# A change to a kernel

A Trainium2 kernel in raw Bass. Each change is traced through the code before it is run; then its result is given, and at the end why.

## The inputs

From the reference program:

~~~python
kernel_name = 'mk_sandwich_d2_jaxref_r8_80c9d9'
~~~

The reference program's inputs, by name, type and shape:

~~~text
L0_attn_x: float32 [4, 1024, 128]
L0_attn_w_q: float32 [128, 1024]
L0_attn_w_k: float32 [128, 1024]
L0_attn_w_v: float32 [128, 1024]
L0_attn_w_u: float32 [1024, 128]
L0_attn_b_u: float32 [128]
L0_ffn_gate_w: float32 [128, 8]
L0_ffn_gate_b: float32 [8]
L0_ffn_rw1: float32 [8, 128, 256]
L0_ffn_rb1: float32 [8, 256]
L0_ffn_rw2: float32 [8, 128, 256]
L0_ffn_rb2: float32 [8, 256]
L0_ffn_rw3: float32 [8, 256, 128]
L0_ffn_rb3: float32 [8, 128]
L0_ffn_sw1: float32 [2, 128, 256]
L0_ffn_sb1: float32 [2, 256]
L0_ffn_sw2: float32 [2, 128, 256]
L0_ffn_sb2: float32 [2, 256]
L0_ffn_sw3: float32 [2, 256, 128]
L0_ffn_sb3: float32 [2, 128]
L1_attn_norm1_w: float32 [128]
L1_attn_norm2_w: float32 [128]
L1_attn_g_wq: float32 [128, 128]
L1_attn_g_kv_down: float32 [128, 32]
L1_attn_g_k_up: float32 [32, 32]
L1_attn_g_v_up: float32 [32, 32]
L1_attn_g_wo: float32 [128, 128]
L1_attn_l_wq: float32 [128, 128]
L1_attn_l_wk: float32 [128, 32]
L1_attn_l_wv: float32 [128, 32]
L1_attn_l_wo: float32 [128, 128]
L1_ffn_norm_gamma: float32 [128]
L1_ffn_slot_norm_gamma: float32 [128]
L1_ffn_slot_embeds: float32 [8, 64, 128]
L1_ffn_w1: float32 [8, 128, 512]
L1_ffn_b1: float32 [8, 512]
L1_ffn_w2: float32 [8, 512, 128]
L1_ffn_b2: float32 [8, 128]
~~~

## The kernel

This version passes the check below. Parts that the changes do not touch are left out, as marked.

~~~python
import numpy as np
import concourse.bass as bass
from concourse import mybir
from contextlib import ExitStack
F32 = mybir.dt.float32
F32R = mybir.dt.float32r
BF16 = mybir.dt.bfloat16
U32 = mybir.dt.uint32
I32 = mybir.dt.int32
ALU = mybir.AluOpType
ACT = mybir.ActivationFunctionType
AX = mybir.AxisListType
ds = bass.ds
P = 128
BATCH, SEQ, D = 4, 1024, 128
NB = SEQ // P
NBLK = BATCH * NB
HALF = 512
# ... lines 19 to 31 left out
def layernorm_parts(dve, chain, x_of, out_of, t, count, half=0.5):
    def statistics(blks):
        for blk in blks:
# ... lines 35 to 48 left out
        for blk in blks:
# ... lines 50 to 54 left out
def layernorm(*args):
    for part in layernorm_parts(*args):
        part()
# ... lines 58 to 60 left out
class NormTiles:
    def __init__(self, ctx, nc, name):
        sb = lambda n, shape: ctx.enter_context(nc.sbuf_tensor(f"{name}_{n}", shape, F32))
        sem = lambda n: ctx.enter_context(nc.semaphore(f"{name}_{n}"))
# ... lines 65 to 68 left out
A_HEADS, A_HD = 16, 64
PAIRS = A_HEADS // 2
ALL_PAIRS = BATCH * PAIRS
HALVES = 2 * BATCH
KEYS_SCALE = 1.0 / A_HD
A_UNITS = [[(0, 0, 0, 512)], [(1, 0, 128, 384)], [(2, 0, 256, 256), (3, 256, 384, 128)],
           *([(j, 0, 0, 512)] for j in range(5)), [(5, 0, 128, 384)], [(6, 0, 256, 256), (7, 256, 384, 128)]]
UNITS_A_PAIR = len(A_UNITS)
# ... lines 77 to 80 left out
CUTS_UP_TO = [sum(len(diagonals(v)) for v in range(u + 1)) for u in range(UNITS_A_PAIR)]
ADD_HALVES = 7
adds_of = lambda u: 2 if u == ADD_HALVES else len(A_UNITS[u])
ADDS_UP_TO = [sum(adds_of(v) for v in range(u + 1) if v not in FIRST_OF_CHUNK) for u in range(UNITS_A_PAIR)]
CUTS, ADDS = CUTS_UP_TO[-1], ADDS_UP_TO[-1]
IN_RING = [u for u in range(UNITS_A_PAIR) if u not in FIRST_OF_CHUNK]
RING = 4
MAX_UNITS = [[(0, 0, 0, 128), (1, 128, 0, 256)], [(2, 0, 0, 384)], [(3, 0, 0, 512)], [(4, 0, 0, 512)],
             [(5, 0, 0, 512)], [(4, 0, 512, 128), (5, 128, 512, 256)], [(6, 0, 0, 512)], [(6, 0, 512, 384)],
# ... lines 90 to 120 stand in the diff
        def sb(name, shape, dt=F32):
            return ctx.enter_context(nc.sbuf_tensor("a_" + name, shape, dt))
        def pb(name, shape):
            return ctx.enter_context(nc.psum_tensor("a_" + name, shape, F32))
        def sem(name):
            sems.append(nc.alloc_semaphore(name="a_" + name))
# ... lines 127 to 129 left out
        w_u = sb("w_u", [P, PAIRS, D])
        b_u = sb("b_u", [P, D])
        x_norm = sb("x_norm", [P, NB, D])
        y = x_norm
# ... lines 134 to 139 left out
        v_half = [sb(f"v{i}", [P, NB, HALF]) for i in range(2)]
        first = [sb(f"first{c}", [P, 2, HALF]) for c in range(2)]
        ring = [sb(f"ring{i}", [P, 2, HALF]) for i in range(RING)]
        outT = sb("outT", [P, OUT_SLOTS, SEQ])
# ... lines 144 to 154 left out
        mx_ps = pb("mx", [P, 2, HALF])
        o_ps = pb("o_ps", [P, HALF])
        p_ps = pb("p_ps", [P, HALF])
        offset = norm.gap
        raw = outT
# ... lines 160 to 163 left out
        qk_done, qk_hi_done, qk_lo_done = sem("qk_done"), sem("qk_hi_done"), sem("qk_lo_done")
        v_done, v_kept = sem("v_done"), sem("v_kept")
        scored, exp_done, cut, added = sem("scored"), sem("exp_done"), sem("cut"), sem("added")
        maxed, max_read, max_ready = sem("maxed"), sem("max_read"), sem("max_ready")
        turned, shift_kept = sem("turned"), sem("shift_kept")
        pv_done, o_kept = sem("pv_done"), sem("o_kept")
        summed, sums_kept = sem("summed"), sem("sums_kept")
        inv_ready, out_kept = sem("inv_ready"), sem("out_kept")
        y_done, y_kept = sem("y_done"), sem("y_kept")
        offset_ready, y_normed, x_normed, residual_done = (sem(n) for n in (
            "offset_ready", "y_normed", "x_normed", "residual_done"))
        rows_of = lambda h: slice(h * A_HD, (h + 1) * A_HD)
# ... lines 176 to 179 left out
        with nc.Block() as block:
            @block.sync
            def _(sp):
                def fetch(batches, signal):
                    src = g.inputs["L0_attn_x"][batches[0]:batches[-1] + 1].rearrange("b (t p) n -> p (b t) n", p=P)
                    sp.dma_start(g.x[:, batches[0] * NB:(batches[-1] + 1) * NB, :], src).then_inc(signal, 16)
# ... lines 186 to 189 left out
                sp.dma_start(w_u[:], g.inputs["L0_attn_w_u"].rearrange("(t p) n -> p t n", p=P)).then_inc(x_loaded, 16)
                sp.dma_start(b_u[:], g.inputs["L0_attn_b_u"].partition_broadcast(P)).then_inc(x_loaded, 16)
            @block.scalar
            def _(act):
                act.activation(ident_r[:], g.ident[:], ACT.Copy)
                act.wait_ge(loaded, 3 * 16)
                for n in range(3):
                    act.activation(w_hl[:, 2 * n, :], raw[:, n, :], ACT.Copy).then_inc(split_hi, 1)
# ... lines 198 to 208 left out
            def _(dve):
                dve.wait_ge(first_x_loaded, 16)
                layernorm(dve, Chain(dve, norm.chain), lambda blk: g.x[:, blk, :], lambda blk: x_norm[:, blk, :], norm, 0)
# ... lines 212 to 216 left out
        with nc.Block() as block:
            @block.gpsimd
            def _(pool):
                def cut_diagonals(n, u):
                    for i, off in enumerate(diagonals(u)):
                        block_on_diagonal = probs_of(n, u)[:, :, off:off + P]
                        pool.wait_ge(exp_done, n * UNITS_A_PAIR + u + 1)
                        pool.affine_select(block_on_diagonal, block_on_diagonal, pattern=[[0, 2], [1, P]],
                                           compare_op=ALU.is_ge, fill=0.0, base=0, channel_multiplier=-1).then_inc(cut, 1)
                def add_up(n, u, part=None):
# ... lines 227 to 229 left out
                    if part is None:
                        pieces = [(slice(0, 2), off, q, w) for _, off, q, w in A_UNITS[u]]
                    else:
                        before += part
                        pieces = [(slice(part, part + 1), off, q, w) for _, off, q, w in A_UNITS[u]]
                    for i, (h, off, q, w) in enumerate(pieces):
                        pool.wait_ge(exp_done, n * UNITS_A_PAIR + u + 1)
                        pool.wait_ge(pv_done, n * UNITS_A_PAIR + FIRST_OF_CHUNK[c] + 1)
# ... lines 238 to 242 left out
                def scale_output(n, c):
                    out = outT[:, n % OUT_SLOTS, c * HALF:(c + 1) * HALF]
# ... lines 245 to 247 left out
                def root_and_offset(count):
                    if count % 2 == 0:
                        pool.wait_ge(x_normed, count)
                    elif count > 1:
                        pool.wait_ge(y_normed, count - 1)
# ... lines 253 to 256 left out
                for n in range(ALL_PAIRS):
                    for u in range(UNITS_A_PAIR):
# ... lines 259 to 273 left out
                        if (u == 3 and n % PAIRS == 3 and n // PAIRS + 1 < BATCH
                                or u == 2 and n % PAIRS == 2 and n > PAIRS):
                            root_and_offset(normed)
                            normed += 1
                add_up(ALL_PAIRS - 1, 9)
                for c in range(2):
                    scale_output(ALL_PAIRS - 1, c)
                inverse_root(pool, norm, g.minus_half[:, 0:NB], normed)
                assert normed == 2 * BATCH - 1
            @block.tensor
            def _(pe):
                shared = [None]
                def take_shared(user, count):
                    if shared[0]:
# ... lines 288 to 294 stand in the diff
                    cols = slice(half * HALF, (half + 1) * HALF)
                    w_hi, w_lo = (w_hl[:, 2 * qk + part, m % PAIRS * P:(m % PAIRS + 1) * P] for part in range(2))
                    todo = split_passes((w_hi, w_lo), (xT_hi[b % 2][:, cols], xT_lo[b % 2][:, cols]))
# ... lines 298 to 311 stand in the diff
                    if b:
                        pe.wait_ge(x_normed, 2 * (b - 1) + c + 1)
                    else:
                        pe.wait_ge(norm.chain, NORM_STEPS)
                    for t in range(4):
                        last = pe.transpose(p_ps[:, t * P:(t + 1) * P], x_norm[:, c * 4 + t, :], g.ident[:])
                    last.then_inc(xT_done, 1)
                def output(b, t):
                    take_shared(y_kept, 4 * b + t + 1)
                    pe.wait_ge(out_kept, 2 * PAIRS * (b + 1))
# ... lines 322 to 333 stand in the diff
                    last.then_inc(summed, 1)
                def maxima(m, k):
                    if m or k:
                        pe.wait_ge(max_read, m * MAXES + k)
                    if k == 0:
# ... lines 339 to 348 stand in the diff
                    for i, off, key, w in MAX_UNITS[k]:
                        for h in range(2):
                            last = pe.matmul(mx_ps[:, h, off:off + w], q_hi[m % 2][rows_of(h), i * P:(i + 1) * P],
                                             k_hi[m % 2][rows_of(h), key:key + w], start=True, stop=True)
                    last.then_inc(maxed, 1)
                def turn_maxima(m, c):
                    pe.wait_ge(max_ready, 2 * m + c + 1)
                    for t in range(4):
                        last = pe.matmul(mx_ps[:, 0, t * P:(t + 1) * P], spread[:, t, :], ident_r[:],
                                         start=True, stop=True)
                    last.then_inc(turned, 1)
                def score(n, u):
                    c = chunk_of(u)
                    if n * UNITS_A_PAIR + u >= 2:
                        pe.wait_ge(exp_done, n * UNITS_A_PAIR + u - 1)
# ... lines 364 to 369 left out
                    for j, off, first_q, w in A_UNITS[u]:
# ... lines 371 to 373 left out
                        todo = [(k[:, keys], q[:, cols]), (k[:, keys], ql[:, cols]), (kl[:, keys], q[:, cols]),
                                (minus_one[:], shift[c][:, in_chunk])]
                        for i, (a, r) in enumerate(todo):
                            for h in range(2):
                                last = pe.matmul(out[:, h, off:off + w], a[rows_of(h)], r[rows_of(h)],
                                                 start=i == 0, stop=i == len(todo) - 1)
                    last.then_inc(scored, 1)
                def weigh(n, u):
                    c = chunk_of(u)
                    pe.wait_ge(exp_done, n * UNITS_A_PAIR + u + 1)
                    pe.wait_ge(cut, n * CUTS + CUTS_UP_TO[u])
                    if u == 0 and n % 4 == 0:
                        pe.wait_ge(v_kept, NB * (n // 4) + NB)
                    if u in FIRST_OF_CHUNK and 2 * n + c:
                        pe.wait_ge(o_kept, 2 * n + c)
                    for j, off, first_q, w in A_UNITS[u]:
                        for h in range(2):
                            head = (n % 4 * 2 + h) * A_HD
                            last = pe.matmul(o_ps[rows_of(h), first_q:first_q + w],
                                             v_half[n // 4 % 2][:, j, head:head + A_HD],
# ... lines 394 to 440 stand in the diff
                def keep_shift(m, c):
                    act.wait_ge(turned, 2 * m + c + 1)
                    act.activation(shift[c][:], mx_ps[:, 0, :], ACT.Copy).then_inc(shift_kept, 1)
                def keep_output(n, c):
                    act.wait_ge(pv_done, n * UNITS_A_PAIR + LAST_OF_CHUNK[c] + 1)
                    act.activation(outT[:, n % OUT_SLOTS, c * HALF:(c + 1) * HALF], o_ps[:], ACT.Copy).then_inc(o_kept, 1)
                def keep_sums(n, c):
                    act.wait_ge(summed, 2 * n + c + 1)
                    if n:
                        act.wait_ge(out_kept, 2 * (n - 1) + c + 1)
                    act.activation(row_inv[c][:], mx_ps[:, 1, :], ACT.Copy).then_inc(sums_kept, 1)
                def exponentials(n, u):
                    act.wait_ge(scored, n * UNITS_A_PAIR + u + 1)
                    if u in FIRST_OF_CHUNK:
                        if n:
                            act.wait_ge(summed, 2 * (n - 1) + chunk_of(u) + 1)
                    elif n * len(IN_RING) + IN_RING.index(u) >= RING:
                        was_n, was_i = divmod(n * len(IN_RING) + IN_RING.index(u) - RING, len(IN_RING))
                        act.wait_ge(pv_done, was_n * UNITS_A_PAIR + IN_RING[was_i] + 1)
                        act.wait_ge(added, was_n * ADDS + ADDS_UP_TO[IN_RING[was_i]])
                    w = width_of(u)
                    act.activation(probs_of(n, u)[:, :, 0:w], st_ps[u % 2][:, :, 0:w], ACT.Exp).then_inc(exp_done, 1)
                def normalize_blocks(out, x, done, root, start):
                    act.wait_ge(offset_ready, root)
                    for blk in range(start, start + 4):
                        last = act.activation(out[:, blk, :], x[:, blk, :], ACT.Identity, scale=norm.rstd[:, blk:blk + 1],
                                              bias=offset[:, blk:blk + 1])
# ... lines 468 to 508 stand in the diff
                        ins = dve.scalar_tensor_tensor(k_lo[m % 2][:, cols], p_ps[:], KEYS_SCALE,
                                                       k_hi[m % 2][:, cols].bitcast(F32), ALU.mult, ALU.subtract)
                    else:
                        ins = dve.tensor_tensor(q_lo[m % 2][:, cols], p_ps[:], q_hi[m % 2][:, cols].bitcast(F32),
                                                ALU.subtract)
                    ins.then_inc(qk_lo_done, 1)
                def low_input(b, c):
                    cols = slice(c * HALF, (c + 1) * HALF)
                    dve.wait_ge(xT_hi_done, 2 * b + c + 1)
                    dve.tensor_tensor(xT_lo[b % 2][:, cols], p_ps[:], xT_hi[b % 2][:, cols].bitcast(F32),
                                      ALU.subtract).then_inc(xT_lo_done, 1)
                def read_maxima(m, k):
                    dve.wait_ge(maxed, m * MAXES + k + 1)
                    if k in PARTIAL:
                        i = MAX_UNITS[k][0][0]
                        last = dve.tensor_reduce(part_max[:, i, :], mx_ps[:], AX.X, ALU.max)
                    else:
                        for part, (i, off, key, w) in enumerate(reversed(MAX_UNITS[k])):
                            if i >= 4:
                                dve.wait_ge(max_read, m * MAXES + {4: 4, 5: 5, 6: 7, 7: 9}[i])
                            for h in range(2):
                                so_far = part_max[:, i, h:h + 1] if i >= 4 else -3e38
                                last = dve.tensor_tensor_reduce(masked[1 - part][:, h, 0:w], mx_ps[:, h, off:off + w],
                                                                g.mask_wide[:, HALF - w:HALF], 1.0, so_far, ALU.add,
                                                                ALU.max, largest[:, i, h:h + 1])
                    last.then_inc(max_read, 1)
                def spread_maxima(m, c):
                    dve.wait_ge(max_read, m * MAXES + (3 if c == 0 else MAXES))
# ... lines 537 to 541 left out
                def invert_sums(n, c):
                    dve.wait_ge(sums_kept, 2 * n + c + 1)
                    dve.reciprocal(row_inv[c][:], row_inv[c][:]).then_inc(inv_ready, 1)
                def add_bias(b, t):
                    dve.wait_ge(y_done, 4 * b + t + 1)
                    dve.tensor_tensor(y[:, 2 * t:2 * t + 2, :], p_ps[:, 0:2 * P].rearrange("p (t n) -> p t n", t=2),
                                      b_u[:].unsqueeze(1).to_broadcast([P, 2, D]), ALU.add).then_inc(y_kept, 1)
# ... lines 549 to 556 left out
                def finished(b):
                    y_of = lambda blk: y[:, blk, :]
                    half = NB // 2
                    def residual(part):
                        blks = slice(part * half, (part + 1) * half)
                        x_part = g.x[:, b * NB + part * half:b * NB + (part + 1) * half, :]
                        dve.wait_ge(y_normed, 2 * b + part + 1)
# ... lines 564 to 569 left out
                    return [when_kept] + parts[1:] + [lambda part=part: residual(part) for part in range(2)]
                def finished_last(b, count):
                    y_of = lambda blk: y[:, blk, :]
                    x_all = g.x[:, b * NB:(b + 1) * NB, :]
                    dve.wait_ge(y_kept, 4 * b + 4)
                    layernorm(dve, chain, y_of, y_of, norm, count)
                    chain.did(dve.tensor_tensor(x_all, x_all, y[:], ALU.add))
# ... lines 577 to 614 stand in the diff
        nc.all_engine_barrier()
E_ROUTED, E_SHARED = 8, 2
EXPERTS = E_ROUTED + E_SHARED
HID = 256
HB = HID // P
TOP = 8
# ... lines 621 to 635 left out
class AttentionWeights:
    LOADS = 16
    def __init__(self, ctx, nc):
        sb = lambda n, shape: ctx.enter_context(nc.sbuf_tensor(f"g_{n}", shape, F32))
        both = lambda n, shape: [sb(f"{n}{i}", shape) for i in range(2)]
# ... lines 641 to 643 left out
        self.rows_of = sb("rows_of", [P, 2])
    def load(self, sp, g, loaded):
        for layer, (wq, wk, wo, nw, rope) in enumerate((
# ... lines 647 to 650 left out
            if layer == 0:
                sp.dma_start(self.rows_of[:], g.inputs["c_rows_of"]).then_inc(loaded, 16)
# ... lines 653 to 663 left out
def mixture_layer0(nc, g):
    with ExitStack() as ctx:
# ... lines 666 to 676 left out
        x_norm = sb("x_norm", [P, NB, D])
# ... lines 678 to 694 left out
        part = [sb(f"part{i}", [P, 4, D]) for i in range(2)]
# ... lines 696 to 717 left out
        with nc.Block() as block:
            @block.sync
            def _(sp):
# ... lines 721 to 723 left out
                for letter, e0, n, w_sem, b_sem, w3_sem in (("s", E_ROUTED, E_SHARED, sw_loaded, sb_loaded, sw3_loaded),
# ... lines 725 to 728 left out
                    with nc.allow_non_contiguous_dma(reason="biases, one value per partition"):
                        for j in range(2):
                            src = g.inputs[f"L0_ffn_{letter}b{j + 1}"].rearrange("e (h p) -> p (e h)", p=P)
                            sp.dma_start(b12[:, j, e0:e0 + n, :].rearrange("p e h -> p (e h)"), src).then_inc(b_sem, 16)
# ... lines 733 to 767 left out
            def _(pe):
                def turn_input(b, c):
                    if c:
                        pe.wait_ge(xT_lo_done, b * 2 + 1)
                    elif b:
                        pe.wait_ge(b3_kept, b * 2)
                    pe.wait_ge(norm.chain, normed_by(b, c))
                    for t in range(4):
                        last = pe.transpose(aux[:, t * P:(t + 1) * P], x_norm[:, c * 4 + t, :], g.ident[:])
                    last.then_inc(xT_done, 1)
                def logits(b):
# ... lines 779 to 781 left out
                    for t in range(NB):
                        cols = slice((b * NB + t) * P, (b * NB + t + 1) * P)
                        todo = split_passes((xT_hi[:, cols], xT_lo[:, cols]), (gate_hl[:, 0, :], gate_hl[:, 1, :]))
# ... lines 785 to 855 left out
            def _(act):
                def keep_high(b, c):
                    act.wait_ge(xT_done, b * 2 + c + 1)
                    act.activation(xT_hi[:, cols_of(b, c)], aux[:], ACT.Copy).then_inc(xT_hi_done, 1)
                def keep_gates(b, c):
# ... lines 861 to 863 left out
                    act.activation(gatesT[c][:], aux[0:EXPERTS, :], ACT.Copy).then_inc(gatesT_kept, 1)
                def keep_b3(b, c):
# ... lines 866 to 868 left out
                    act.activation(b3_part[c][:], as_blocks(aux), ACT.Copy).then_inc(b3_kept, 1)
# ... lines 870 to 881 left out
                act.activation(gate_hl[:, 0, :], gate_w[:], ACT.Copy).then_inc(gate_hi_done, 1)
                act.wait_ge(sw_loaded, 2 * 16)
                for e in range(E_ROUTED, EXPERTS):
                    act.activation(w_hi[:, e], w12[:, e], ACT.Copy).then_inc(shared_hi, 1)
# ... lines 886 to 903 left out
            def _(dve):
# ... lines 905 to 1004 left out
                def weigh(u):
                    b, p, c = batch_of_unit(u), place_of_unit(u), half_of_unit(u)
                    dve.wait_ge(down_done, u + 1)
                    if u == 0:
                        dve.wait_ge(shared_gates, 1)
                    if p == E_SHARED and c == 0:
                        dve.wait_ge(gates_ready, b + 1)
                    if p and part_user(u) in M_ADDED:
                        dve.wait_ge(added, M_ADDED[part_user(u)])
                    dve.tensor_tensor(part[u % 2][:] if p else sums_of(b, c), as_blocks(down[u % 2]),
                                      gates[:, blocks_of(b, c), expert_of_unit(u)].unsqueeze(2).to_broadcast([P, 4, D]),
                                      ALU.mult).then_inc(weighed, 1)
# ... lines 1017 to 1064 left out
QK = (HEADS + KV) * HD
SLOT = 32
# ... lines 1067 to 1106 left out
        for n, what, x, part in steps:
# ... lines 1108 to 1164 left out
def layer1_attention(nc, g):
    with ExitStack() as ctx:
# ... lines 1167 to 1171 left out
        both = lambda name, shape, dt=F32: [sb(f"{name}{i}", shape, dt) for i in range(2)]
        w_in, w_o, w_up, rows_of = g.weights.w_in, g.weights.w_o, g.weights.w_up, g.weights.rows_of
        cos, sin, normed = g.weights.cos, g.weights.sin, g.normed
        normedT = sb("normedT", [P, SEQ])
        qk = sb("qk", [P, NB, QK])
        part = [sb(f"part{i}", [P, NB * QK]) for i in range(2)]
# ... lines 1178 to 1186 left out
        outT = both("outT", [P, SEQ])
# ... lines 1188 to 1190 left out
        s_ps = [ctx.enter_context(nc.psum_tensor(f"g_s_ps{i}", [P, SEQ], F32)) for i in range(2)]
        o_ps = ctx.enter_context(nc.psum_tensor("g_o_ps", [P, SEQ], F32))
        x_ps = [ctx.enter_context(nc.psum_tensor(f"g_x_ps{i}", [P, HALF], F32)) for i in range(2)]
# ... lines 1194 to 1228 left out
        with nc.Block() as block:
# ... lines 1230 to 1295 left out
            def _(pe):
# ... lines 1297 to 1303 left out
                def turn_heads(k, x, i, half):
                    pe.wait_ge(slots_ready, x * (1 + GQ) + i + 1)
                    src = k_slots if i == 0 else q_slots[i - 1]
                    turn(k, lambda t: src[:, half * NB // 2 + t, :].bitcast(F32))
                def turn_input(k, x, half):
                    if x:
                        pe.wait_ge(normed_ready, x)
                    turn(k, lambda t: normed[:, half * NB // 2 + t, :])
# ... lines 1312 to 1315 left out
                def project(k, x, quarter):
                    x_read(pe, "input", x, 0, quarter // 2)
                    if not is_local(x):
                        x_read(pe, "latent", x, 0, quarter // 2)
                    for i in range(2):
                        blk = quarter * 2 + i
                        out = x_ps[k % 2][:, i * 256:i * 256 + 192]
                        rows = slice(blk * P, (blk + 1) * P)
                        if is_local(x):
                            last = pe.matmul(out, normedT[:, rows], w_in[1][:], start=True, stop=True)
                        else:
                            pe.matmul(out[:, 0:D], normedT[:, rows], w_in[0][:, 0:D], start=True, stop=True)
                            last = pe.matmul(out[:, D:], latT[:, rows], w_up[:], start=True, stop=True)
                    last.then_inc(x_filled, 1)
# ... lines 1330 to 1360 left out
                def score(r, n, unit):
# ... lines 1362 to 1371 left out
                    for i in range(2):
                        rows = slice(i * 2 * SLOT, (i + 1) * 2 * SLOT)
# ... lines 1374 to 1387 left out
                def weigh(r, n, c):
# ... lines 1389 to 1450 left out
            def _(act):
                def read_bank(k):
                    _, _, what, x, i, half = USES[k]
                    src = x_ps[k % 2]
# ... lines 1455 to 1466 left out
                    else:
                        blks = slice(i * NB // 2 + half * 2, i * NB // 2 + half * 2 + 2)
                        src = src[:].rearrange("p (t n) -> p t n", t=2)
# ... lines 1470 to 1478 left out
                def exponents(r, n):
                    step, kb = r * STEPS + n, key_block(r, n)
                    for unit, (j, at_once, a, e) in enumerate(units_of(r, kb)):
# ... lines 1482 to 1487 left out
                        src = s_ps[u % 2][:].rearrange("p (k n) -> p k n", k=2)[:, :, 0:at_once * (e - a)]
# ... lines 1489 to 1508 left out
            def _(dve):
                own, norm_chain = Chain(dve, chain), Chain(dve, norm1.chain)
                def read_bank(k):
                    _, _, what, x, i, half = USES[k]
                    src = x_ps[k % 2]
# ... lines 1514 to 1525 left out
                    elif what == "project":
                        blks = slice(i * NB // 2 + half * 2, i * NB // 2 + half * 2 + 2)
                        src = src[:].rearrange("p (t n) -> p t n", t=2)
# ... lines 1529 to 1546 left out
                def keep_output(x, h, c):
                    dve.wait_ge(pv_done, steps_up_to(x, h * NB + last_of_half(x, c)))
                    dve.tensor_copy(outT[h % 2][:, cols_of(c)], o_ps[:, cols_of(c)]).then_inc(o_kept, 1)
# ... lines 1550 to 1726 left out
def soft_mixture(nc, g, out):
    with ExitStack() as ctx:
# ... lines 1729 to 1732 left out
        both = lambda name, shape, dt=F32: [sb(f"{name}{i}", shape, dt) for i in range(2)]
# ... lines 1734 to 1761 left out
        inner_ready, factor_ready, offset_ready, x_normed = (sem(n) for n in (
# ... lines 1763 to 1766 left out
        mix_done, y_normed, x_done, stored = sem("mix_done"), sem("y_normed"), sem("x_done"), sem("stored")
# ... lines 1768 to 1776 left out
        with nc.Block() as block:
# ... lines 1778 to 1803 left out
            def _(pe):
# ... lines 1805 to 1811 left out
                def turn_input(b):
                    if b:
                        pe.wait_ge(x_normed, b)
                    for half in range(2):
                        k = T_USE_AT["input", b, half]
                        bank_free(k)
                        for t in range(4):
                            last = pe.transpose(tr[k % 2][:, t * P:(t + 1) * P], xn[b % 2][:, half * 4 + t, :], g.ident[:])
                        last.then_inc(filled, 1)
                def score(i):
# ... lines 1822 to 1840 left out
                def turn(j):
# ... lines 1842 to 1846 left out
                    for half in range(2):
                        k = T_USE_AT["unit", j, half]
                        bank_free(k)
                        for t in range(4):
                            piece = exps[j % 3][:, (half * 4 + t) * P:(half * 4 + t + 1) * P]
# ... lines 1852 to 1887 left out
                def mix_out(b):
                    use_read(pe, "experts", b, 0)
                    if b >= 2:
                        pe.wait_ge(y_normed, 2 * (b - 1))
# ... lines 1892 to 1928 left out
            def _(act):
                def normalize(b):
# ... lines 1931 to 1934 left out
                    last.then_inc(x_normed, 1)
                def keep_input(b):
                    for half in range(2):
                        k = T_USE_AT["input", b, half]
                        act.wait_ge(filled, k + 1)
                        act.activation(xT_hi[b % 2][:, half * HALF:(half + 1) * HALF], tr[k % 2][:],
                                       ACT.Copy).then_inc(read_act, 1)
                def exponentials(i):
                    u = i % UNITS
                    act.wait_ge(max_done, i + 1)
                    if i >= 3:
                        act.wait_ge(filled, T_USE_AT["unit", i - 3, 1] + 1)
                    pieces = 1 if BY_SLOTS(u) else 2
                    for p in range(pieces):
                        cols = slice(p * SEQ // pieces, (p + 1) * SEQ // pieces)
                        n = u // 2 if BY_SLOTS(u) else UNITS_A + u // 2 * 2 + p
                        act.activation(exps[i % 3][:, cols], logits[i % 3][:, cols], ACT.Exp, bias=minus_max[:, n:n + 1],
                                       accum_out=sums[:, n:n + 1]).then_inc(exp_done, 1)
                def move(j):
                    k = T_USE_AT["unit", j, 0]
                    act.wait_ge(filled, k + 1)
                    act.activation(unit_place(j, 0), tr[k % 2][:].rearrange("p (t n) -> p t n", t=4),
                                   ACT.Copy).then_inc(read_act, 1)
# ... lines 1958 to 1968 left out
                def keep_experts(b):
                    k = T_USE_AT["experts", b, 0]
                    act.wait_ge(filled, k + 1)
                    act.activation(eo[b], tr[k % 2][:].rearrange("p (q n) -> p q n", q=SB), ACT.Copy).then_inc(read_act, 1)
                def normalize_mixed(b):
# ... lines 1974 to 1976 left out
                    for half in range(2):
# ... lines 1978 to 1980 left out
                        last.then_inc(y_normed, 1)
                keep_input(0)
                act.wait_ge(slots_turned, 1)
                act.activation(snT[0][:], logits[0][:, 0:SLOTS], ACT.Copy).then_inc(sn_hi, 1)
# ... lines 1985 to 2006 left out
            def _(dve):
# ... lines 2008 to 2051 left out
                def norm_of_mixed(b):
# ... lines 2053 to 2055 left out
                    if b:
                        dve.wait_ge(y_normed, 2 * b)
# ... lines 2058 to 2069 left out
                def finish(b):
                    for half in range(2):
                        dve.wait_ge(y_normed, 2 * b + half + 1)
                        x_half = x_of(b)[:, blocks_of(half), :]
                        dve.tensor_tensor(x_half, x_half, mixed[b % 2][:, blocks_of(half), :], ALU.add).then_inc(x_done, 1)
                def last_residual():
                    blocks = lambda blk: g.hidden[:, NBLK - NB + blk, :]
# ... lines 2077 to 2087 left out
                for i in range(ALL_UNITS + LAG):
# ... lines 2089 to 2098 left out
                    if b + 1 < BATCH:
                        if u < 2:
                            statistics(input_of(b + 1), range(u * NB // 2, (u + 1) * NB // 2))
                        if u == 2:
                            if b:
                                dve.wait_ge(x_normed, b)
# ... lines 2105 to 2190 left out
~~~

## The check

Each version is built for the chip and then run in the instruction-level simulator with its race detector on. The run must end, and the outputs must be finite and agree with the reference within bounds. A version can fail by a data race, a semaphore race, a deadlock, NaN or inf, wrong values, a read of memory that it has not written, or a refusal by the build. The simulator fills memory that was never written with NaN and refuses most reads of bytes that still belong to an earlier tile.

## Change 1, to the kernel above

~~~diff
--- before.py
+++ after.py
@@ -90,31 +90,45 @@
              [(7, 0, 0, 512)], [(7, 0, 512, 512)]]
 MAXES = len(MAX_UNITS)
 PARTIAL = (3, 4, 6, 8)
-MAXES_EARLY = {0: (0, 7), 3: (1, 0), 6: (1, 3), 7: (1, 4), 8: (1, 5), 9: (1, 6)}
-MAXES_LATE = {0: (0, 8), 1: (0, 9), 3: (1, 1), 4: (1, 2)}
-PROJECTIONS = {0: 0, 1: 1, 3: 2, 4: 3}
-INVERSES = {2: 0, 5: 1}
-FINISHING = {1: {6: (0, 1), 7: (1, 2), 8: (2, 4), 9: (4, 5)}, 2: {8: (5, 6), 9: (6, 7)}}
-NORMALIZING = {2: {6: (0, 2), 7: (2, 4)}, 3: {2: (4, 5)}}
-BLOCKS_FINISHED, BLOCKS_NORMALIZED = {6: 0, 7: 4}, {6: 0, 8: 4}
+MAXES_FIRST = {0: (0, 7), 2: (1, 1), 3: (1, 3), 4: (1, 5)}
+MAXES_MIDDLE = {0: (0, 8), 1: (1, 0)}
+MAXES_LAST = {0: (0, 9), 2: (1, 2), 3: (1, 4), 4: (1, 6)}
+IS_KEYS = (1, 0, 0, 1)
+PHASES = UNITS_A_PAIR // 2
+PROJECTED_IN = {0: (1, 1), 1: (1, 2), 2: (1, 3), 4: (2, 0)}
+LOW_IN = {0: (1, 0), 1: (1, 1), 2: (1, 2), 3: (1, 3)}
+INVERSES = {1: 0, 2: 1}
+FINISHING = {1: {3: (0, 2), 4: (2, 5)}, 2: {4: (5, 7)}}
+NORMALIZING = {2: {3: (0, 4)}, 3: {1: (4, 5)}}
+BLOCKS_FINISHED, BLOCKS_NORMALIZED = {3: (0, 4)}, {2: (0,), 3: (4,)}
 OUT_SLOTS = PAIRS + 1
-def values_of_slot(n, s):
+def values_of_phase(n, t):
     half = n // 4 + 1
     if n < 0:
-        groups = {5: (0, 1, 2), 6: (3, 4), 7: (5,), 8: (6,), 9: (7,)}
-        return [(0, blk) for blk in groups.get(s, ())]
-    if half >= HALVES or s not in (2, 5):
+        return [(0, blk) for blk in {1: (0, 1), 2: (2, 3), 3: (4, 5), 4: (6, 7)}.get(t, ())]
+    if half >= HALVES or t not in (1, 3):
         return []
-    return [(half, n % 4 * 2 + s // 5)]
-def outputs_of_slot(n, s):
-    blocks = {6: (0,), 7: (1,), 8: (2,), 9: (3,)}
-    return [(n // PAIRS - 1, t) for t in blocks.get(s, ())] if n >= PAIRS and n % PAIRS == 0 else []
-def inputs_of_slot(n, s):
-    return [(n // PAIRS + 1, s // 9)] if n % PAIRS == 3 and n // PAIRS + 1 < BATCH and s in (7, 9) else []
-def maxima_of_slot(n, table, s):
-    if s not in table:
+    return [(half, n % 4 * 2 + t // 3)]
+def values_in_maxima(n, t):
+    return n >= 0 and t == 1
+def outputs_of_phase(n, t):
+    b, pair = n // PAIRS - 1, n % PAIRS
+    if b < 0:
         return []
-    ahead, k = table[s]
+    if n == ALL_PAIRS:
+        return [(b, k) for k in range(4)] if t == 4 else []
+    return {(0, 4): [(b, 0)], (1, 0): [(b, 1)], (1, 1): [(b, 2)], (1, 2): [(b, 3)]}.get((pair, t), [])
+def inputs_of_phase(n, t):
+    return [(n // PAIRS + 1, t - 3)] if n % PAIRS == 3 and n // PAIRS + 1 < BATCH and t >= 3 else []
+def projections_of_phase(n, table, t):
+    if t not in table:
+        return []
+    ahead, k = table[t]
+    return [(n + ahead, k)] if n + ahead < ALL_PAIRS else []
+def maxima_of_phase(n, table, t):
+    if t not in table:
+        return []
+    ahead, k = table[t]
     return [(n + ahead, k)] if 0 <= n + ahead < ALL_PAIRS else []
 def attention_layer0(nc, g):
     with ExitStack() as ctx:
@@ -288,7 +302,7 @@
                         pe.wait_ge(*shared[0])
                     shared[0] = (user, count)
                 def project(m, k):
-                    b, half, qk = m // PAIRS, k // 2, 1 - k % 2
+                    b, half, qk = m // PAIRS, k // 2, IS_KEYS[k]
                     take_shared(qk_lo_done, 4 * m + k + 1)
                     if m % PAIRS == 0:
                         pe.wait_ge(xT_lo_done, 2 * b + 2)
@@ -298,14 +312,19 @@
                     for i, (a, r) in enumerate(todo):
                         last = pe.matmul(p_ps[:], a, r, start=i == 0, stop=i == len(todo) - 1)
                     last.then_inc(qk_done, 1)
-                def project_values(half, blk):
+                def project_values(half, blk, in_maxima, m):
                     b = half // 2
-                    take_shared(v_kept, NB * half + blk + 1)
+                    if in_maxima:
+                        pe.wait_ge(max_read, m * MAXES + 1)
+                        out = mx_ps[:, 0, :]
+                    else:
+                        take_shared(v_kept, NB * half + blk + 1)
+                        out = p_ps[:]
                     pe.wait_ge(xT_lo_done, 2 * b + 2)
                     toks, cols = slice(blk * P, (blk + 1) * P), slice(half % 2 * HALF, (half % 2 + 1) * HALF)
                     todo = split_passes((xT_hi[b % 2][:, toks], xT_lo[b % 2][:, toks]), (w_hl[:, 4, cols], w_hl[:, 5, cols]))
                     for i, (a, r) in enumerate(todo):
-                        last = pe.matmul(p_ps[:], a, r, start=i == 0, stop=i == len(todo) - 1)
+                        last = pe.matmul(out, a, r, start=i == 0, stop=i == len(todo) - 1)
                     last.then_inc(v_done, 1)
                 def turn_input(b, c):
                     take_shared(xT_lo_done, 2 * b + c + 1)
@@ -322,12 +341,13 @@
                     for i in range(2):
                         blk = 2 * t + i
                         for p in range(PAIRS):
-                            last = pe.matmul(p_ps[:, i * P:(i + 1) * P],
-                                             outT[:, (b * PAIRS + p) % OUT_SLOTS, blk * P:(blk + 1) * P], w_u[:, p, :],
-                                             start=p == 0, stop=p == PAIRS - 1)
+                            rows = outT[:, (b * PAIRS + p) % OUT_SLOTS, blk * P:(blk + 1) * P]
+                            for h in range(2):
+                                last = pe.matmul(p_ps[rows_of(h), i * P:(i + 1) * P], rows[:, rows_of(h)], w_u[:, p, :],
+                                                 start=p == 0, stop=p == PAIRS - 1)
                     last.then_inc(y_done, 1)
                 def add_rows(n, c):
-                    pe.wait_ge(max_read, min(MAXES * (n + 2 if c else n + 1) + (0 if c else 3), MAXES * ALL_PAIRS))
+                    pe.wait_ge(max_read, min(MAXES * (n + 2) + 1 if c else MAXES * (n + 1) + 3, MAXES * ALL_PAIRS))
                     pe.wait_ge(added, n * ADDS + ADDS_UP_TO[LAST_OF_CHUNK[c]])
                     for h in range(2):
                         last = pe.matmul(mx_ps[rows_of(h), 1, :], ones[:], first[c][:, h, :], start=True, stop=True)
@@ -339,10 +359,15 @@
                         pe.wait_ge(qk_hi_done, 4 * m + 2)
                         if m:
                             pe.wait_ge(shift_kept, 2 * m)
+                    if k == 1:
                         if m > 1:
                             pe.wait_ge(sums_kept, 2 * (m - 1))
+                        for half, blk in values_of_phase(m - 1, 1) if m else ():
+                            pe.wait_ge(v_kept, NB * half + blk + 1)
+                    if k == 5:
+                        pe.wait_ge(qk_hi_done, 4 * m + 4)
                     if k == 3:
-                        pe.wait_ge(qk_hi_done, 4 * m + 4)
+                        pe.wait_ge(qk_hi_done, 4 * m + 3)
                         pe.wait_ge(shift_kept, 2 * m + 1)
                         if m:
                             pe.wait_ge(sums_kept, 2 * m - 1)
@@ -394,47 +419,64 @@
                                              probs_of(n, u)[:, h, off:off + w], start=j == 0, stop=True,
                                              skip_group_check=True)
                     last.then_inc(pv_done, 1)
+                def add_up_and_weigh(n, t):
+                    if t == 0 and n > 0:
+                        weigh(n - 1, UNITS_A_PAIR - 2)
+                        weigh(n - 1, UNITS_A_PAIR - 1)
+                    if t == 1:
+                        if 0 <= n < ALL_PAIRS:
+                            weigh(n, 0)
+                        if n > 0:
+                            add_rows(n - 1, 1)
+                        if 0 <= n < ALL_PAIRS:
+                            weigh(n, 1)
+                    if t == 2 and 0 <= n < ALL_PAIRS:
+                        weigh(n, 2)
+                        add_rows(n, 0)
+                        weigh(n, 3)
+                    if t > 2 and 0 <= n < ALL_PAIRS:
+                        weigh(n, 2 * t - 2)
+                        weigh(n, 2 * t - 1)
                 for c in range(2):
                     turn_input(0, c)
+                project(0, 0)
                 for n in range(-1, ALL_PAIRS + 1):
                     running, m = 0 <= n < ALL_PAIRS, n + 1
-                    for s in range(UNITS_A_PAIR):
+                    for t in range(PHASES):
+                        for of, k in maxima_of_phase(n, MAXES_FIRST, t):
+                            maxima(of, k)
                         if running:
-                            score(n, s)
-                        for of, k in maxima_of_slot(n, MAXES_EARLY, s):
+                            score(n, 2 * t)
+                        for of, k in maxima_of_phase(n, MAXES_MIDDLE, t):
                             maxima(of, k)
-                        if running and s > 0:
-                            weigh(n, s - 1)
-                        elif n > 0 and s == 0:
-                            weigh(n - 1, UNITS_A_PAIR - 1)
-                        if n > 0 and s == 2:
-                            add_rows(n - 1, 1)
-                        if running and s == 2:
+                        if running:
+                            score(n, 2 * t + 1)
+                        for of, k in maxima_of_phase(n, MAXES_LAST, t):
+                            maxima(of, k)
+                        for b, c in inputs_of_phase(n, t):
+                            turn_input(b, c)
+                        for b, part in outputs_of_phase(n, t):
+                            output(b, part)
+                        add_up_and_weigh(n, t)
+                        if t == 2 and m < ALL_PAIRS:
+                            turn_maxima(m, 0)
+                        for half, blk in values_of_phase(n, t):
+                            project_values(half, blk, values_in_maxima(n, t), m)
+                        for of, k in projections_of_phase(n, PROJECTED_IN, t):
+                            project(of, k)
+                        if t == 0 and running:
                             turn_maxima(n, 1)
-                        if running and s == 5:
-                            add_rows(n, 0)
-                        if m < ALL_PAIRS and s == 5:
-                            turn_maxima(m, 0)
-                        if m < ALL_PAIRS and s in PROJECTIONS:
-                            project(m, PROJECTIONS[s])
-                        for half, blk in values_of_slot(n, s):
-                            project_values(half, blk)
-                        for b, c in inputs_of_slot(n, s):
-                            turn_input(b, c)
-                        for b, t in outputs_of_slot(n, s):
-                            output(b, t)
-                        for of, k in maxima_of_slot(n, MAXES_LATE, s):
-                            maxima(of, k)
             @block.scalar
             def _(act):
                 def keep_projection(m, k):
-                    half, qk = k // 2, 1 - k % 2
+                    half, qk = k // 2, IS_KEYS[k]
                     act.wait_ge(qk_done, 4 * m + k + 1)
                     out = (q_hi, k_hi)[qk][m % 2][:, half * HALF:(half + 1) * HALF]
                     act.activation(out, p_ps[:], ACT.Copy, scale=KEYS_SCALE if qk else 1.0).then_inc(qk_hi_done, 1)
-                def keep_values(half, blk):
+                def keep_values(half, blk, in_maxima):
                     act.wait_ge(v_done, NB * half + blk + 1)
-                    act.activation(v_half[half % 2][:, blk, :], p_ps[:], ACT.Copy).then_inc(v_kept, 1)
+                    src = mx_ps[:, 0, :] if in_maxima else p_ps[:]
+                    act.activation(v_half[half % 2][:, blk, :], src, ACT.Copy).then_inc(v_kept, 1)
                 def keep_input(b, c):
                     act.wait_ge(xT_done, 2 * b + c + 1)
                     act.activation(xT_hi[b % 2][:, c * HALF:(c + 1) * HALF], p_ps[:], ACT.Copy).then_inc(xT_hi_done, 1)
@@ -468,41 +510,43 @@
                     last.then_inc(done, 1)
                 for c in range(2):
                     keep_input(0, c)
+                keep_projection(0, 0)
                 for n in range(-1, ALL_PAIRS + 1):
                     running, m = 0 <= n < ALL_PAIRS, n + 1
-                    for s in range(UNITS_A_PAIR):
+                    for t in range(PHASES):
                         if running:
-                            exponentials(n, s)
-                        if n > 0 and s == 0:
+                            exponentials(n, 2 * t)
+                            exponentials(n, 2 * t + 1)
+                        for b, c in inputs_of_phase(n, t):
+                            keep_input(b, c)
+                        if n > 0 and t == 0:
                             keep_output(n - 1, 1)
-                        if running and s == 3:
+                        if n > 0 and t == 1:
+                            keep_sums(n - 1, 1)
+                        if running and t == 2:
                             keep_output(n, 0)
-                        if n > 0 and s == 2:
-                            keep_sums(n - 1, 1)
-                        if running and s == 2:
+                            keep_sums(n, 0)
+                        if m < ALL_PAIRS and t == 2:
+                            keep_shift(m, 0)
+                        for half, blk in values_of_phase(n, t):
+                            keep_values(half, blk, values_in_maxima(n, t))
+                        for of, k in projections_of_phase(n, PROJECTED_IN, t):
+                            keep_projection(of, k)
+                        if running and t == 0:
                             keep_shift(n, 1)
-                        if running and s == 5:
-                            keep_sums(n, 0)
-                        if m < ALL_PAIRS and s == 5:
-                            keep_shift(m, 0)
-                        if m < ALL_PAIRS and s in PROJECTIONS:
-                            keep_projection(m, PROJECTIONS[s])
-                        for half, blk in values_of_slot(n, s):
-                            keep_values(half, blk)
-                        if n % PAIRS == 2 and n > PAIRS and s in BLOCKS_FINISHED:
-                            normalize_blocks(y, y, y_normed, 2 * (n // PAIRS), BLOCKS_FINISHED[s])
-                        if n % PAIRS == 3 and n // PAIRS + 1 < BATCH and s in BLOCKS_NORMALIZED:
+                        if n % PAIRS == 2 and n > PAIRS and t in BLOCKS_FINISHED:
+                            for start in BLOCKS_FINISHED[t]:
+                                normalize_blocks(y, y, y_normed, 2 * (n // PAIRS), start)
+                        if n % PAIRS == 3 and n // PAIRS + 1 < BATCH and t in BLOCKS_NORMALIZED:
                             b = n // PAIRS + 1
                             if b > 1:
                                 act.wait_ge(residual_done, 2 * (b - 1))
-                            normalize_blocks(x_norm, g.x[:, b * NB:(b + 1) * NB, :], x_normed, 2 * b - 1,
-                                             BLOCKS_NORMALIZED[s])
-                        for b, c in inputs_of_slot(n, s):
-                            keep_input(b, c)
+                            for start in BLOCKS_NORMALIZED[t]:
+                                normalize_blocks(x_norm, g.x[:, b * NB:(b + 1) * NB, :], x_normed, 2 * b - 1, start)
             @block.vector
             def _(dve):
                 def low_projection(m, k):
-                    half, qk = k // 2, 1 - k % 2
+                    half, qk = k // 2, IS_KEYS[k]
                     cols = slice(half * HALF, (half + 1) * HALF)
                     dve.wait_ge(qk_hi_done, 4 * m + k + 1)
                     if qk:
@@ -577,38 +621,40 @@
                     chain.settle()
                 finishing = {b: finished(b) for b in range(BATCH - 1)}
                 normalizing = {b: normalized(b) for b in range(1, BATCH)}
-                def pieces_of_slot(n, s):
+                def pieces_of_phase(n, t):
                     b, pair = divmod(n, PAIRS)
                     pieces = []
-                    if n > 0 and b >= 1 and s in FINISHING.get(pair, {}):
-                        start, stop = FINISHING[pair][s]
+                    if n > 0 and b >= 1 and t in FINISHING.get(pair, {}):
+                        start, stop = FINISHING[pair][t]
                         pieces += finishing[b - 1][start:stop]
-                    if n > 0 and b + 1 < BATCH and s in NORMALIZING.get(pair, {}):
-                        start, stop = NORMALIZING[pair][s]
+                    if n > 0 and b + 1 < BATCH and t in NORMALIZING.get(pair, {}):
+                        start, stop = NORMALIZING[pair][t]
                         pieces += normalizing[b + 1][start:stop]
                     return pieces
                 for c in range(2):
                     low_input(0, c)
                 for n in range(-1, ALL_PAIRS + 1):
                     running, m = 0 <= n < ALL_PAIRS, n + 1
-                    for s in range(UNITS_A_PAIR):
-                        for of, k in maxima_of_slot(n, MAXES_EARLY, s):
+                    for t in range(PHASES):
+                        for of, k in maxima_of_phase(n, MAXES_FIRST, t):
                             read_maxima(of, k)
-                        for of, k in maxima_of_slot(n, MAXES_LATE, s):
+                        for of, k in projections_of_phase(n, LOW_IN, t):
+                            low_projection(of, k)
+                        for of, k in maxima_of_phase(n, MAXES_MIDDLE, t):
                             read_maxima(of, k)
-                        if running and s == 1:
+                        for of, k in maxima_of_phase(n, MAXES_LAST, t):
+                            read_maxima(of, k)
+                        if running and t == 0:
                             spread_maxima(n, 1)
-                        if m < ALL_PAIRS and s == 4:
+                        if m < ALL_PAIRS and t == 2:
                             spread_maxima(m, 0)
-                        if m < ALL_PAIRS and s in PROJECTIONS:
-                            low_projection(m, PROJECTIONS[s])
-                        for b, c in inputs_of_slot(n, s):
+                        for b, c in inputs_of_phase(n, t):
                             low_input(b, c)
-                        for b, t in outputs_of_slot(n, s):
-                            add_bias(b, t)
-                        if s in INVERSES and 0 <= n - 1 < ALL_PAIRS:
-                            invert_sums(n - 1, INVERSES[s])
-                        for piece in pieces_of_slot(n, s):
+                        for b, part in outputs_of_phase(n, t):
+                            add_bias(b, part)
+                        if t in INVERSES and 0 <= n - 1 < ALL_PAIRS:
+                            invert_sums(n - 1, INVERSES[t])
+                        for piece in pieces_of_phase(n, t):
                             piece()
                 finished_last(BATCH - 1, 2 * BATCH - 1)
         nc.clear_and_free_semaphores(sems)
~~~

### Trace

1. The diff, hunk by hunk.
 - Tables: ten slots become five phases, projections run partly two pairs ahead, and `IS_KEYS` reorders them to keys/queries/queries/keys.
 - `project_values` may write `mx_ps[:, 0, :]` instead of `p_ps`.
 - `output` splits each matmul by `rows_of(h)`.
 - `add_rows` gets a new `max_read` count.
 - `maxima` moves `sums_kept` from k=0 to k=1, adds `v_kept` at k=1, and changes `qk_hi_done` at k=3 and k=5.
 - The PE, ACT and DVE loops are reordered. The Pool loop is untouched.

2. Do the `IS_KEYS` waits still cover the operands? k=0 is keys half 0, k=1 and k=2 are query halves, k=3 is keys half 1. Maxima 0 waits `4m+2`. Maxima 3 reads query block 4 with keys 0:512 and waits `4m+3`. Maxima 5 reads keys from 512 and waits `4m+4`. The order of maxima on PE is (n,7),(n,8),(n,9),(n+1,0..6); DVE reads them in the same order. This closes.

3. Does project(n+2,0) overwrite keys still in use? `k_hi[n%2]` half 0 is rewritten by `keep_projection(n+2,0)` at phase 4. ACT waits `qk_done`, raised by a PE matmul issued after score(n,9), and the Trainium skill states that matmuls complete in program order. `k_lo` is rewritten in iteration n+1, after `qk_hi_done`. Both are ordered.

4. `p_ps` sharing. At pair 3, phase 3, the sequence is turn_input, values; at phase 4 it is turn_input, project(n+2,0). ACT and DVE follow the same order. At pair 1, output(b,1) at phase 0 waits for low_projection(n+1,0), which DVE does before `add_bias`. At n=-1, project(0,0) stands before the loop and low(0,0) comes at phase 0. At n=32 the four outputs stand at phase 4, after inversions at phases 1 and 2. `take_shared` orders each reuse.

5. `output` operand legality: `rows[:, rows_of(h)]` has K=128 and M=64, and the output starts at partition 0 or 64. The two halves interleave groups in one bank, but the Trainium skill says `first_mm` clears per bank and quadrant, and the halves lie in different quadrants. The i=0 columns finish before i=1 starts. Legal.

6. Deadlock: exponentials(n,3) waits for `summed` of add_rows(n-1,1), which PE reaches at phase 1 after score(n,3). That score needs exp_done only through unit 1. add_rows needs maxima(n+1,0) read, whose waits are met by ACT and DVE at phase 0. weigh(n,0) needs keep_output(n-1,1), on ACT at phase 0. weigh(n,3) needs keep_output(n,0), which follows exponentials(n,5). exponentials(n,4) and (n,5) need weigh(n-1,8) and (n-1,9), issued at phase 0. No cycle in the printed lines; the Pool's order at lines 259 to 273 is left out.

7. Normalization: y is normalized at pair 2 phase 3 and its residuals follow at phase 4. The last normalizing piece comes at pair 3 phase 1, ahead of `root_and_offset` at u=3. ACT normalizes x at phases 2 and 3, and turn_input reads at phases 3 and 4. The relative order holds.

8. `mx_ps` bank 0 (values), middle trip n=10: PE does maxima(11,0), then `pe.wait_ge(max_read, m * MAXES + 1)`, then writes bank 0. ACT copies it, and maxima(11,1) waits for `v_kept`. turn_maxima(10,1) was protected by `shift_kept` at maxima(11,0). Closed. For n≥28, `half` is 8, so no values exist.

9. `mx_ps` bank 1 (row sums), middle trip n=10. add_rows(9,1) writes bank 1 at phase 1; keep_sums(9,1) reads it. At phase 2 maxima(11,1) waits `sums_kept, 2 * (m - 1)` = 20, exactly the count after keep_sums(9,1). Only then does add_rows(10,0) write bank 1 again. The order comes solely from that maxima wait.

10. Last trip, n=31: m=32, and `maxima_of_phase` requires `n + ahead < ALL_PAIRS`, so maxima(32,1) does not exist and its wait vanishes. Is there another wait? PE at phase 1 issues score(31,2), score(31,3), weigh(31,0), add_rows(30,1), weigh(31,1). At phase 2 it issues score(31,4), score(31,5), weigh(31,2), add_rows(31,0). There are no inputs, outputs, values or projections at this n.
 - score(31,5) waits exp_done 314, meaning units 0 to 3.
 - weigh(31,2) waits exp_done 313 and the Pool's `cut`; unit 2 is not first of a chunk, so no `o_kept` wait.
 - add_rows(31,0) waits max_read min(323,320)=320, reached at phase 0, and `added` for units 1 and 2, whose printed waits are exp_done and pv_done.

11. ACT at n=31, phase 1: exponentials(31,2), exponentials(31,3), then keep_sums(30,1), which reads `mx_ps[:, 1, :]`. Phase 2 starts with exponentials(31,4). Thus keep_sums(30,1) lies after the last increment PE has waited for, exp_done 314. Nothing printed in `add_rows` names `sums_kept`. So PE's write of bank 1 in add_rows(31,0) is unordered with ACT's read of the same bank.

12. Did the old code have this order at n=31? There add_rows(n,0) stood at slot 5, after weigh(n,4), which waits for exp_done of unit 4. keep_sums(n-1,1) stood at slot 2, before exponentials(n,3). ACT is strict FIFO, so that wait came after the read. The move to before weigh(n,3) removed this cover.

13. Could the Pool close it? Only if its omitted lines run scale_output(30,1), which waits on `inv_ready` after keep_sums(30,1), ahead of add_up(31,2). The printed lines do not show that. The omitted lines of `score` could also hold a wait, but none of the visible code suggests one on `sums_kept`.

14. The next tail, n=32: add_rows(31,1) overwrites bank 1 after keep_sums(31,0). weigh(31,8) waits for exp_done of unit 8, which ACT issues after keep_sums(31,0). Ordered.

15. Ranking: the only fault found is the last-pair reuse of `mx_ps` bank 1. score(31,5) may give ACT time to finish, so values would probably be right, but no semaphore orders the pair. The forecast is a reported data race between PE and ACT on that bank. The remaining doubt is the omitted Pool order.

Verdict before the run: it fails with a data race (chance of passing: 25 in 100).

### Result

The version failed with a data race.

~~~text
PsumBankConflict: PSUM bank conflict (core 0): PE WRITE(a_mx) and the earlier Activation READ(a_mx) both use PSUM bank 5, partitions 0-31, and nothing orders them: the earlier instruction is Activation instruction #754 and engine PE is only synchronized with Activation instructions through #753.
Prior Instruction I-13059 : ACT Activation wait:S[a_out_kept]>=60 out=[dt.float32@a_row_inv1_set:[[512, 128], [1, 512]]] in=[dt.float32@a_mx_set+512:[[1024, 128], [1, 512]], 0, 1, 0] func=ActivationFunctionType.Copy  update:S[a_sums_kept]++1
Current Instruction I-10759 :  PE Matmult wait:S[a_added]>=344 out=[dt.float32@a_mx_set+512:[[1024, 64], [1, 512]]] in=[dt.float32@a_first0_set:[[1024, 128], [1, 512]], dt.float32@a_ones_set:[[64, 128], [1, 64]]] start_tensor_calc=True stop_tensor_calc=True tile_size=(128, 64) tile_position=(0, 0) 
~~~

## Trying a fix

Step 11 found this. The ACT copy waiting `a_out_kept>=60` is `keep_sums(30, 1)`; the PE matmul waiting `a_added>=344` is `add_rows(31, 0)`. `add_rows` itself must wait for the preceding copy, count `2 * n + c`, covering both halves on every pair.

~~~diff
--- before.py
+++ after.py
@@ -349,4 +349,6 @@
                 def add_rows(n, c):
                     pe.wait_ge(max_read, min(MAXES * (n + 2) + 1 if c else MAXES * (n + 1) + 3, MAXES * ALL_PAIRS))
+                    if 2 * n + c:
+                        pe.wait_ge(sums_kept, 2 * n + c)
                     pe.wait_ge(added, n * ADDS + ADDS_UP_TO[LAST_OF_CHUNK[c]])
                     for h in range(2):
~~~

`keep_sums` raises `sums_kept` in the order (0,0), (0,1), (1,0), so `2 * n + c` counts exactly the previous reader of bank 1, 62 at the reported write. That copy stands earlier on ACT and needs only row sums already issued, so a deadlock is unlikely; the left-out Pool order is the small doubt. A fault in the final trip, not reached by the failed run, is the larger risk. Chance of passing: 87 in 100.

The patched version passed the check.

The clean run confirms that waiting in `add_rows` orders PE's write behind ACT's read; the patched version was not run on a chip. It cures the fault and keeps the schedule. Before the last pair the maxima waits already cover both halves, and for pair 31 `weigh(31, 8)`, issued in trip n = 32, covers the second, so only the first lacked order. By the printed lines, placing `add_rows(n, 0)` after `weigh(n, 3)` would also serve; that was not run.

The forecast's "needs only row sums already issued" is false: `keep_sums` also waits for `out_kept`. Its "exactly the previous reader of bank 1" holds for row-sum copies alone, since `read_maxima` reads that bank too.

## Why change 1 failed

The rule is the Trainium skill's: accesses by two engines to one PSUM bank and quadrant must be ordered. Before the change, ACT issued `keep_sums` of the previous pair ahead of unit 3's exponential, so the `exp_done` wait in `score(n, 5)` covered the read on every pair, the last included.

On a chip an overlap raises `PSUM_COLLISION` and can corrupt the sums. Whether this pair overlaps there is not run.

The trace in hindsight. The decisive steps are 10 and 11: the missing maxima wait at n = 31, and the newest `exp_done` count falling just short of the copy.

Step 9 is false in "solely from that maxima wait". At n = 10 `maxima(11, 1)` also waits `v_kept` 29, and ACT runs that `keep_values` after `keep_sums(9, 1)`.

Step 12 is true of the cover it names, but it leaves out `score(n, 5)`, whose wait for unit 3 already covered the read in the old order. That cover went because `keep_sums` moved behind `exponentials(n, 3)`. Placed after `weigh(31, 3)`, `add_rows(31, 0)` would still be ordered, since that call also waits `o_kept` 63, which `keep_output(31, 0)` raises after `keep_sums(30, 1)`.

Step 13's doubt about left-out Pool and `score` lines is settled by "only synchronized with Activation instructions through #753". Step 15's probably right values are a guess, not run.

To carry over. When a reschedule leaves a PSUM bank's reuse ordered by a wait inside another, conditional call, check the last trip, where that call is skipped. Compare the newest count the writer has waited for with where the reader now stands in its queue.
